# A change to a kernel

A Trainium2 kernel in Tile for eight cores. Each change is traced through the code before it is run; then its result is given, and at the end why.

## The inputs

From the reference program:

~~~python
kernel_name = 'mk_xattn_ffn_d1_seqx_r8_02c0a2'
~~~

The reference program's inputs, by name, type and shape, before any split over the cores:

~~~text
x: bfloat16 [4, 256, 128]
ctx_512: bfloat16 [4, 64, 64]
L0_xattn_Wk: bfloat16 [128, 128]
L0_xattn_bk: bfloat16 [128]
L0_xattn_Wq: bfloat16 [128, 128]
L0_xattn_bq: bfloat16 [128]
L0_xattn_Wv: bfloat16 [128, 128]
L0_xattn_bv: bfloat16 [128]
L0_xattn_Wck: bfloat16 [64, 128]
L0_xattn_bck: bfloat16 [128]
L0_xattn_Wcq: bfloat16 [128, 128]
L0_xattn_bcq: bfloat16 [128]
L0_xattn_Wcv: bfloat16 [64, 128]
L0_xattn_bcv: bfloat16 [128]
L0_xattn_Wp: bfloat16 [128, 128]
L0_xattn_bp: bfloat16 [128]
L0_ffn_Wr: bfloat16 [128, 32]
L0_ffn_br: bfloat16 [32]
L0_ffn_Wg_s: bfloat16 [128, 64]
L0_ffn_bg_s: bfloat16 [64]
L0_ffn_Wu_s: bfloat16 [128, 64]
L0_ffn_bu_s: bfloat16 [64]
L0_ffn_Wd_s: bfloat16 [64, 128]
L0_ffn_bd_s: bfloat16 [128]
L0_ffn_Wg: bfloat16 [32, 128, 64]
L0_ffn_bg: bfloat16 [32, 64]
L0_ffn_Wu: bfloat16 [32, 128, 64]
L0_ffn_bu: bfloat16 [32, 64]
L0_ffn_Wd: bfloat16 [32, 64, 128]
L0_ffn_bd: bfloat16 [32, 128]
~~~

## The kernel

This version passes the check below.

~~~python
import ml_dtypes
import numpy as np
from concourse import bass, mybir
from concourse.libnrt import PhysicalAddress, get_dma_mask_from_physical
from concourse.replica_groups import logical_to_physical_core_id
ACT = mybir.ActivationFunctionType
ALU = mybir.AluOpType
AX = mybir.AxisListType
BF = mybir.dt.bfloat16
F32 = mybir.dt.float32
NE = 8
EPS = 1e-5
P_ = "L0_xattn_"
F_ = "L0_ffn_"
def input_shard_spec():
    batch = ("core_a", "core_b")
    return {"x": (batch, None, None), "ctx_512": (batch, None, None)}
def parity_table():
    t = np.zeros((8, 128, 320), np.float32)
    for r in range(8):
        a = r % 2
        t[r, :, 0:128] = np.eye(128) * (1 - a)
        t[r, :, 128:256] = np.eye(128) * a
        pp, q = np.arange(64)[:, None], np.arange(64)[None, :]
        t[r, 0:64, 256:320] = pp <= q
        t[r, 64:128, 256:320] = pp <= q - (1 - a)
    return t.astype(ml_dtypes.bfloat16)
def static_table():
    t = np.zeros((128, 132), np.float32)
    t[:, 0:128] = np.eye(128)
    for hh in range(4):
        t[:, 128 + hh] = (np.arange(128) % 32) // 8 == hh
    return t.astype(ml_dtypes.bfloat16)
def chunk_table():
    return np.kron(np.eye(16), np.ones((1, 128))).astype(ml_dtypes.bfloat16)
def kernel(tc, ins, outs):
    nc = tc.nc
    PE, V, A, G, SP = nc.tensor, nc.vector, nc.scalar, nc.gpsimd, nc.sync
    out = outs[0]
    ptab = nc.inline_tensor(parity_table(), name="ptab")
    stab = nc.inline_tensor(static_table(), name="stab")
    ctab = nc.inline_tensor(chunk_table(), name="ctab")
    X, F = (lambda n: ins[P_ + n]), (lambda n: ins[F_ + n])
    with (
        tc.sbuf_pool(name="w", bufs=1) as wp,
        tc.psum_pool(name="ps", bufs=3) as ps,
        tc.psum_pool(name="pm", bufs=1) as pm,
        tc.manual_schedule(),
    ):
        def sb(shape, name, dt=BF):
            return wp.tile(shape, dt, name=name)
        def load(eng, src, shape, name):
            t = sb(shape, name)
            eng.dma_start(out=t[:], in_=src)
            return t
        def mm(o, l, r, start=True, stop=True, **kw):
            return PE.matmul(o, lhsT=l, rhs=r, start=start, stop=stop, **kw)
        def stile(name):
            return ps.tile([128, 1024], F32, name=name, tag="s")
        x_sb = load(SP, ins["x"][0].rearrange("(p a) c -> p a c", a=2), [128, 2, 128], "x_sb")
        A.preload_act_table_set("natural_log_exp_and_others")
        ctx = load(A, ins["ctx_512"][0], [64, 64], "ctx")
        wck = load(A, X("Wck")[:, :], [64, 128], "wck")
        wq = load(A, X("Wq")[:, :], [128, 128], "wq")
        wk = load(A, X("Wk")[:, :], [128, 128], "wk")
        wcq = load(A, X("Wcq")[:, :], [128, 128], "wcq")
        st = load(G, stab[:, :], [128, 132], "st")
        pid = SP.partition_id()
        ct = load(SP, ptab[bass.ds(pid, 1), :, :].rearrange("o p f -> p (o f)"), [128, 320], "ct")
        rows = sb([1, 1184], "rows")
        R = {}
        off = 0
        for n, k in [(P_ + "bq", 128), (P_ + "bk", 128), (P_ + "bcq", 128), (P_ + "bck", 128),
                     (P_ + "bv", 128), (P_ + "bcv", 128), (P_ + "bp", 128),
                     (F_ + "br", 32), (F_ + "bg_s", 64), (F_ + "bu_s", 64), (F_ + "bd_s", 128)]:
            R[n] = rows[:, off : off + k]
            off += k
        def load_row(n):
            G.dma_start(out=R[n], in_=ins[n].rearrange("(o n) -> o n", o=1))
        for n in ("bq", "bk", "bcq", "bck", "bv", "bcv"):
            load_row(P_ + n)
        wv = load(SP, X("Wv")[:, :], [128, 128], "wv")
        wcv = load(SP, X("Wcv")[:, :], [64, 128], "wcv")
        wpj = load(SP, X("Wp")[:, :], [128, 128], "wpj")
        wg = load(SP, F("Wg").rearrange("e c i -> c e i"), [128, 32, 64], "wg")
        wu = load(SP, F("Wu").rearrange("e c i -> c e i"), [128, 32, 64], "wu")
        wr = load(SP, F("Wr")[:, :], [128, 32], "wr")
        wgs = load(SP, F("Wg_s")[:, :], [128, 64], "wgs")
        wus = load(SP, F("Wu_s")[:, :], [128, 64], "wus")
        wd = load(SP, F("Wd").rearrange("e i c -> (e i) c").rearrange("(p k) c -> p k c", k=16), [128, 16, 128], "wd")
        wds = load(SP, F("Wd_s")[:, :], [64, 128], "wds")
        bgu = sb([128, 2, 16], "bgu")
        for z, n in enumerate(("bg", "bu")):
            G.dma_start(out=bgu[:, z, :], in_=F(n).rearrange("e i -> (e i)").rearrange("(p k) -> p k", k=16))
        s16 = load(G, ctab[:, :], [16, 2048], "s16")
        load_row(P_ + "bp")
        for n in ("br", "bg_s", "bu_s", "bd_s"):
            load_row(F_ + n)
        bd4 = sb([128, 128], "bd4")
        G.dma_start(out=bd4[:], in_=F("bd")[:, :].unsqueeze(1).to_broadcast([32, 4, 128]))
        G.tensor_scalar(bd4[:], bd4[:], 0.25, None, op0=ALU.mult)
        ident = st[:, 0:128]
        hm = st[:, 128:132]
        S0, S1 = ct[:, 0:128], ct[:, 128:256]
        mask = ct[:, 256:320]
        ones = sb([1, 256], "ones")
        V.memset(ones[:], 1.0)
        ones1 = ones[:, 0:128]
        epst = sb([128, 1], "epst", F32)
        V.memset(epst[:], EPS)
        P = sb([128, 16, 4, 64], "P")
        Pc = sb([128, 16, 64], "Pc")
        va = sb([128, 2, 16, 9], "va")
        vca = sb([128, 8, 2, 9], "vca")
        V.memset(va[:, :, :, 8:9], 1.0)
        V.memset(vca[:], 0.0)
        V.memset(vca[0:64, :, 0, 8:9], 1.0)
        V.memset(vca[64:128, :, 1, 8:9], 1.0)
        V.memset(P[:, :, 2, :], 0.0)
        st6 = sb([128, 2, 6], "st6", F32)
        mv = sb([128, 2, 2], "mv", F32)
        for a in range(2):
            V.bn_stats(st6[:, a, :], x_sb[:, a, :])
        for a in range(2):
            V.bn_aggr(mv[:, a, :], st6[:, a, :])
        lnv = sb([128, 2], "lnv", F32)
        rstd = sb([128, 2], "rstd", F32)
        A.activation(lnv[:], mv[:, :, 1], ACT.Ln, bias=epst[:])
        A.activation(rstd[:], lnv[:], ACT.Exp, scale=-0.5)
        ctp = pm.tile([64, 64], BF, name="ctp", tag="m")
        PE.transpose(ctp[:], ctx[:], ident[0:64, 0:64])
        ctxT = sb([64, 2, 64], "ctxT")
        V.tensor_copy(ctxT[:], ctp[:].unsqueeze(1).to_broadcast([64, 2, 64]))
        hmf = sb([128, 4], "hmf", F32)
        V.tensor_copy(hmf[:], hm)
        xn = sb([128, 2, 128], "xn")
        for a in range(2):
            V.tensor_scalar(xn[:, a, :], x_sb[:, a, :], mv[:, a, 0:1], rstd[:, a : a + 1], op0=ALU.subtract, op1=ALU.mult)
        pr1 = stile("pr1")
        pr2 = stile("pr2")
        qp, kp = pr1[:, 0:128], pr1[:, 512:768]
        qcp, vp = pr2[:, 0:128], pr2[:, 512:768]
        mm(qp, R[P_ + "bq"], ones1, True, False)
        mm(kp, R[P_ + "bk"], ones[:], True, False)
        mm(qcp, R[P_ + "bcq"], ones1, True, False)
        xtp = pm.tile([128, 2, 128], F32, name="xtp", tag="m")
        for o in range(2):
            mm(xtp[:, o, :], xn[:, 0, :], (S0, S1)[o], True, False)
            mm(xtp[:, o, :], xn[:, 1, :], (S1, S0)[o], False, True)
        xnT = sb([128, 2, 2, 64], "xnT")
        V.tensor_copy(xnT[:, :, 0, :], xtp[:, 0, :].rearrange("p (j q) -> p j q", j=2))
        A.copy(xnT[:, :, 1, :], xtp[:, 1, :].rearrange("p (j q) -> p j q", j=2))
        xq = xnT[:, :, 0, :]
        mm(qp, wq[:], xq, False, True)
        mm(kp, wk[:], xnT[:].rearrange("p a b c -> p (a b c)"), False, True)
        mm(qcp, wcq[:], xq, False, True)
        qbd = sb([128, 4, 128], "qbd")
        V.tensor_tensor(qbd[:, 0:3], qp.unsqueeze(1).to_broadcast([128, 3, 128]),
                        hm[:, 0:3].unsqueeze(2).to_broadcast([128, 3, 128]), op=ALU.mult)
        A.activation(qbd[:, 3, :], qp, ACT.Copy, scale=hmf[:, 3:4])
        kT = sb([128, 256], "kT")
        A.copy(kT[:], kp)
        qcT = sb([128, 128], "qcT")
        A.copy(qcT[:], qcp)
        kcp = pm.tile([128, 64], F32, name="kcp", tag="m")
        mm(kcp[:], R[P_ + "bck"], ones[:, 0:64], True, False)
        mm(kcp[:], wck[:], ctxT[:, 0, :], False, True)
        kcbd = sb([128, 4, 64], "kcbd")
        V.tensor_tensor(kcbd[:], kcp[:].unsqueeze(1).to_broadcast([128, 4, 64]),
                        hm.unsqueeze(2).to_broadcast([128, 4, 64]), op=ALU.mult)
        scale = float(np.float32(1.0 / np.sqrt(8)))
        def rows_of(g):
            return slice(32 * g, 32 * g + 32)
        def banks(tiles, g):
            return tiles[g // 2][:, 512 * (g % 2) : 512 * (g % 2) + 512].rearrange("p (h s q) -> p h s q", h=4, s=2)
        sA = [stile("sA0"), stile("sA1")]
        for g in range(4):
            mm(banks(sA, g)[:, :, 0, :], kT[rows_of(g), 0:128], qbd[rows_of(g), :, 0:64])
        for g in range(4):
            mm(banks(sA, g)[:, :, 1, :], kT[rows_of(g), 128:256], qbd[rows_of(g), :, 64:128])
        for j in range(2):
            mm(vp[:, 128 * j : 128 * j + 128], ones1, R[P_ + "bv"], True, False)
            mm(vp[:, 128 * j : 128 * j + 128], xnT[:, j, :, :].rearrange("p a b -> p (a b)"), wv[:], False, True)
        V.tensor_copy(va[:, :, :, 0:8], vp.rearrange("p (j h d) -> p j h d", j=2, h=16))
        vcp = pm.tile([128, 128], F32, name="vcp", tag="m")
        mm(vcp[:], ones1, R[P_ + "bcv"], True, False)
        mm(vcp[:], ctxT[:].rearrange("p a b -> p (a b)"), wcv[:], False, True)
        for half in range(2):
            pr = slice(64 * half, 64 * half + 64)
            V.tensor_copy(vca[pr, :, half, 0:8], vcp[pr, :].rearrange("p (j two d) -> p j two d", j=8, two=2)[:, :, half, :])
        def expp(t, half):
            A.activation(P[:, 8 * half : 8 * half + 8, 0:4:3, :],
                         t[:].rearrange("p (h s q) -> p h s q", h=8, s=2), ACT.Exp, scale=scale)
        for half in range(2):
            expp(sA[half], half)
            pv = P[:, 8 * half : 8 * half + 8, 0:4:3, :]
            V.tensor_tensor(pv, pv, mask.unsqueeze(1).unsqueeze(1).to_broadcast([128, 8, 2, 64]), op=ALU.mult)
        sB = [stile("sB0"), stile("sB1")]
        for half in range(2):
            for g in (2 * half, 2 * half + 1):
                mm(banks(sB, g)[:, :, 0, :], kT[rows_of(g), 0:128], qbd[rows_of(g), :, 64:128])
            for j in range(2):
                for g in (2 * half, 2 * half + 1):
                    mm(banks(sB, g)[:, 2 * j : 2 * j + 2, 1, :],
                       kcbd[rows_of(g), 2 * j : 2 * j + 2, :].rearrange("p a b -> p (a b)"), qcT[rows_of(g), :])
            sv = sB[half][:].rearrange("p (h s q) -> p h s q", h=8, s=2)
            hs = slice(8 * half, 8 * half + 8)
            A.activation(P[:, hs, 1, :], sv[:, :, 0, :], ACT.Exp, scale=scale)
            A.activation(Pc[:, hs, :], sv[:, :, 1, :], ACT.Exp, scale=scale)
        bank = pm.tile([128, 512], F32, name="bank", tag="x1")
        x1p, shg, shu, rp = bank[:, 0:128], bank[0:64, 128:256], bank[0:64, 256:384], bank[:, 384:512]
        def acc(o, l, r, start=False):
            mm(o, l, r, start, True, skip_group_check=True)
        acc(x1p, S0, x_sb[:, 0, :], True)
        acc(x1p, S1, x_sb[:, 1, :])
        acc(x1p, ones1, R[P_ + "bp"])
        ys = pm.tile([128, 2, 16, 9], F32, name="ys", tag="m")
        for h in range(16):
            acc(ys[:, 0, h, :], P[:, h, 2:4, :].rearrange("p a b -> p (a b)"), va[:, 1, h, :], h == 0)
        for half in range(2):
            for h in range(8 * half, 8 * half + 8):
                acc(ys[:, 0, h, :], P[:, h, 0:2, :].rearrange("p a b -> p (a b)"), va[:, 0, h, :])
            for pr in range(4 * half, 4 * half + 4):
                acc(ys[:, 1, 2 * pr : 2 * pr + 2, :].rearrange("p a b -> p (a b)"), Pc[:, 2 * pr : 2 * pr + 2, :].rearrange("p a b -> p (a b)"),
                    vca[:, pr, :, :].rearrange("p a b -> p (a b)"))
        rec = sb([128, 2, 16], "rec", F32)
        V.reciprocal(rec[:], ys[:, :, :, 8])
        yn = sb([128, 2, 16, 8], "yn")
        V.tensor_tensor(yn[:], ys[:, :, :, 0:8], rec[:].unsqueeze(3).to_broadcast([128, 2, 16, 8]), op=ALU.mult)
        ytp = pm.tile([128, 128], F32, name="ytp", tag="m")
        mm(ytp[:], yn[:, 0].rearrange("p a b -> p (a b)"), ident, True, False)
        mm(ytp[:], yn[:, 1].rearrange("p a b -> p (a b)"), ident, False, True)
        yT = sb([128, 128], "yT")
        V.tensor_copy(yT[:], ytp[:])
        acc(x1p, yT[:], wpj[:])
        s6 = sb([128, 6], "s6", F32)
        mv2 = sb([128, 2], "mv2", F32)
        V.bn_stats(s6[:], x1p)
        V.bn_aggr(mv2[:], s6[:])
        ln2 = sb([128, 1], "ln2", F32)
        rs2 = sb([128, 1], "rs2", F32)
        A.activation(ln2[:], mv2[:, 1:2], ACT.Ln, bias=epst[:])
        A.activation(rs2[:], ln2[:], ACT.Exp, scale=-0.5)
        A.preload_act_table_set("silu_and_others")
        btp = pm.tile([16, 2, 128], F32, name="btp", tag="m")
        bT = sb([16, 2, 128], "bT")
        for z in range(2):
            mm(btp[:, z, :], bgu[:, z, :], ident)
        V.tensor_copy(bT[:], btp[:])
        gu = []
        def gu_tile(c):
            t = stile("gu%d" % c)
            gu.append(t)
            for z in range(2):
                acc(t[:, 512 * z : 512 * z + 512], bT[:, z, :], s16[:, 512 * c : 512 * c + 512], True)
        for c in range(3):
            gu_tile(c)
        xn2 = sb([128, 128], "xn2")
        V.tensor_scalar(xn2[:], x1p, mv2[:, 0:1], rs2[:], op0=ALU.subtract, op1=ALU.mult)
        xt2 = pm.tile([128, 128], BF, name="xt2", tag="m")
        PE.transpose(xt2[:], xn2[:], ident)
        xT = sb([128, 128], "xT")
        V.tensor_copy(xT[:], xt2[:])
        lg = pm.tile([128, 32], F32, name="lg", tag="m")
        mm(lg[:], ones1, R[F_ + "br"], True, False)
        mm(lg[:], xT[:], wr[:], False, True)
        wgf = wg[:].rearrange("p e i -> p (e i)").rearrange("p (q k) -> p k q", k=16)
        wuf = wu[:].rearrange("p e i -> p (e i)").rearrange("p (q k) -> p k q", k=16)
        sil = sb([128, 16, 128], "sil")
        su = sb([128, 16, 128], "su")
        act = sb([128, 16, 128], "act")
        def fl(z, c):
            return z[:, 4 * c : 4 * c + 4, :].rearrange("p a b -> p (a b)")
        def gate_up(c):
            for z, w in enumerate((wgf, wuf)):
                for kk in range(4):
                    acc(gu[c][:, 512 * z + 128 * kk : 512 * z + 128 * kk + 128], w[:, 4 * c + kk, :], xT[:])
        def silu(c):
            A.activation(fl(sil, c), gu[c][:, 0:512], ACT.Silu)
        def su_mul(c):
            V.tensor_tensor(fl(su, c), fl(sil, c), gu[c][:, 512:1024], op=ALU.mult)
        th = sb([128, 32], "th", F32)
        A.activation(th[:], lg[:], ACT.Tanh, scale=0.5)
        top = sb([128, 8], "top", F32)
        V.max(top[:], lg[:])
        rest = sb([128, 32], "rest", F32)
        V.match_replace(rest[:], top[:], lg[:], -3.0e38)
        sel = sb([128, 32], "sel", F32)
        V.tensor_scalar(sel[:], rest[:], -1.0e38, None, op0=ALU.is_le)
        wun = sb([128, 32, 4], "wun")
        ssum = sb([128, 1], "ssum", F32)
        V.scalar_tensor_tensor(wun[:], th[:].unsqueeze(2).to_broadcast([128, 32, 4]), 1.0,
                               sel[:].unsqueeze(2).to_broadcast([128, 32, 4]), op0=ALU.add, op1=ALU.mult)
        gate_up(0)
        silu(0)
        gate_up(1)
        silu(1)
        wtp = pm.tile([128, 128], BF, name="wtp", tag="m")
        PE.transpose(wtp[:], wun[:].rearrange("p a b -> p (a b)"), ident)
        wbc = sb([128, 128], "wbc")
        V.tensor_copy(wbc[:], wtp[:])
        su_mul(0)
        def w_mul(c):
            V.tensor_tensor(act[:, 4 * c : 4 * c + 4, :], su[:, 4 * c : 4 * c + 4, :],
                            wbc[:].unsqueeze(1).to_broadcast([128, 4, 128]), op=ALU.mult)
        gate_up(2)
        silu(2)
        gu_tile(3)
        acc(shg, R[F_ + "bg_s"], ones1)
        acc(shg, wgs[:], xT[:])
        acc(shu, R[F_ + "bu_s"], ones1)
        acc(shu, wus[:], xT[:])
        gate_up(3)
        w_mul(0)
        su_mul(1)
        w_mul(1)
        ssil = sb([64, 128], "ssil")
        A.activation(ssil[:], shg, ACT.Silu)
        silu(3)
        sact = sb([64, 128], "sact")
        V.tensor_tensor(sact[:], ssil[:], shu, op=ALU.mult)
        acc(x1p, ones1, R[F_ + "bd_s"])
        acc(x1p, sact[:], wds[:])
        base = sb([128, 128], "base", F32)
        A.copy(base[:], x1p)
        acc(rp, wbc[:], bd4[:])
        def down(c):
            for k in range(4 * c, 4 * c + 4):
                acc(rp, act[:, k, :], wd[:, k, :])
        down(0)
        down(1)
        su_mul(2)
        w_mul(2)
        down(2)
        rinv = sb([128, 1], "rinv", F32)
        V.reduce_sum(ssum[:], wun[:, :, 0], axis=AX.X)
        V.tensor_scalar(ssum[:], ssum[:], 2e-9, None, op0=ALU.add)
        V.reciprocal(rinv[:], ssum[:])
        su_mul(3)
        w_mul(3)
        down(3)
        fin = sb([128, 128], "fin")
        V.scalar_tensor_tensor(fin[:], rp, rinv[:], base[:], op0=ALU.mult, op1=ALU.add)
        every = sb([128, 8, 128], "every")
        G.memset(every[:], 0.0)
        with tc.collective(replica_groups=[list(range(8))], shared_outs=[every[:]], sems=1) as cc:
            (recv,) = cc.sems
            for arm in tc.SwitchCoreId([mybir.EngineType.Pool]):
                me = arm.logical % 8
                root = logical_to_physical_core_id(arm.logical - me, arm.node_id_4)
                pa = PhysicalAddress.from_phys(root, node_id=arm.node_id_4)
                full = get_dma_mask_from_physical(arm.pa.phys, root)
                bits = [b for b in range(16) if full >> b & 1]
                cc.remote_dma(every[:, me, :], fin[:], remote_sem=recv, pid=pa.pnc, routing_id=pa.rid,
                              dma_engine_mask=sum(1 << b for b in bits[:NE]))
                if me == 0:
                    cc.wait_inc(recv, 8 * NE, acquire=[every[:]])
        SP.dma_start(out=out.rearrange("b (p a) c -> p b (a c)", a=2),
                     in_=every[:].rearrange("p (b a) c -> p b (a c)", a=2))
~~~

## The check

Each version is built for the chip and then run in the instruction-level simulator with its race detector on. The run must end, and the outputs must be finite and agree with the reference within bounds. A version can fail by a data race, a semaphore race, a deadlock, NaN or inf, wrong values, a read of memory that it has not written, or a refusal by the build. The simulator fills memory that was never written with NaN and refuses most reads of bytes that still belong to an earlier tile. Tile gives a tile its slot at its first write; tiles of one tag take their slots in the order in which the code first writes them, while other ready work may be reordered; a deadlock over slots is found when the kernel is built.

## Change 1, to the kernel above

~~~diff
--- before.py
+++ after.py
@@ -32,7 +32,12 @@
         t[:, 128 + hh] = (np.arange(128) % 32) // 8 == hh
     return t.astype(ml_dtypes.bfloat16)
 def chunk_table():
-    return np.kron(np.eye(16), np.ones((1, 128))).astype(ml_dtypes.bfloat16)
+    t = np.zeros((128, 2, 4, 128), np.float32)
+    for c in range(4):
+        for z in range(2):
+            for kk in range(4):
+                t[32 * (2 * (c % 2) + z) + 16 * z + 4 * c + kk, c // 2, kk, :] = 1
+    return t.reshape(128, 1024).astype(ml_dtypes.bfloat16)
 def kernel(tc, ins, outs):
     nc = tc.nc
     PE, V, A, G, SP = nc.tensor, nc.vector, nc.scalar, nc.gpsimd, nc.sync
@@ -43,30 +48,34 @@
     X, F = (lambda n: ins[P_ + n]), (lambda n: ins[F_ + n])
     with (
         tc.sbuf_pool(name="w", bufs=1) as wp,
-        tc.psum_pool(name="ps", bufs=3) as ps,
-        tc.psum_pool(name="pm", bufs=1) as pm,
+        tc.psum_pool(name="ps", bufs=1) as ps,
         tc.manual_schedule(),
     ):
         def sb(shape, name, dt=BF):
             return wp.tile(shape, dt, name=name)
+        def pt(bank, shape, name, dt=F32):
+            return ps.tile(shape, dt, name=name, offset=2048 * bank)
         def load(eng, src, shape, name):
             t = sb(shape, name)
             eng.dma_start(out=t[:], in_=src)
             return t
         def mm(o, l, r, start=True, stop=True, **kw):
             return PE.matmul(o, lhsT=l, rhs=r, start=start, stop=stop, **kw)
-        def stile(name):
-            return ps.tile([128, 1024], F32, name=name, tag="s")
+        def acc(o, l, r, start=False):
+            mm(o, l, r, start, True, skip_group_check=True)
         x_sb = load(SP, ins["x"][0].rearrange("(p a) c -> p a c", a=2), [128, 2, 128], "x_sb")
         A.preload_act_table_set("natural_log_exp_and_others")
-        ctx = load(A, ins["ctx_512"][0], [64, 64], "ctx")
-        wck = load(A, X("Wck")[:, :], [64, 128], "wck")
-        wq = load(A, X("Wq")[:, :], [128, 128], "wq")
-        wk = load(A, X("Wk")[:, :], [128, 128], "wk")
-        wcq = load(A, X("Wcq")[:, :], [128, 128], "wcq")
-        st = load(G, stab[:, :], [128, 132], "st")
-        pid = SP.partition_id()
-        ct = load(SP, ptab[bass.ds(pid, 1), :, :].rearrange("o p f -> p (o f)"), [128, 320], "ct")
+        pid = A.partition_id()
+        ct = load(A, ptab[bass.ds(pid, 1), :, :].rearrange("o p f -> p (o f)"), [128, 320], "ct")
+        wq = load(SP, X("Wq")[:, :], [128, 128], "wq")
+        wk = load(SP, X("Wk")[:, :], [128, 128], "wk")
+        st = load(SP, stab[:, :], [128, 132], "st")
+        wcq = load(SP, X("Wcq")[:, :], [128, 128], "wcq")
+        ctx = load(SP, ins["ctx_512"][0], [64, 64], "ctx")
+        wck = load(SP, X("Wck")[:, :], [64, 128], "wck")
+        wv = load(SP, X("Wv")[:, :], [128, 128], "wv")
+        wcv = load(SP, X("Wcv")[:, :], [64, 128], "wcv")
+        wpj = load(SP, X("Wp")[:, :], [128, 128], "wpj")
         rows = sb([1, 1184], "rows")
         R = {}
         off = 0
@@ -77,27 +86,26 @@
             off += k
         def load_row(n):
             G.dma_start(out=R[n], in_=ins[n].rearrange("(o n) -> o n", o=1))
-        for n in ("bq", "bk", "bcq", "bck", "bv", "bcv"):
+        for n in ("bq", "bk", "bcq", "bck", "bv", "bcv", "bp"):
             load_row(P_ + n)
-        wv = load(SP, X("Wv")[:, :], [128, 128], "wv")
-        wcv = load(SP, X("Wcv")[:, :], [64, 128], "wcv")
-        wpj = load(SP, X("Wp")[:, :], [128, 128], "wpj")
-        wg = load(SP, F("Wg").rearrange("e c i -> c e i"), [128, 32, 64], "wg")
-        wu = load(SP, F("Wu").rearrange("e c i -> c e i"), [128, 32, 64], "wu")
-        wr = load(SP, F("Wr")[:, :], [128, 32], "wr")
-        wgs = load(SP, F("Wg_s")[:, :], [128, 64], "wgs")
-        wus = load(SP, F("Wu_s")[:, :], [128, 64], "wus")
-        wd = load(SP, F("Wd").rearrange("e i c -> (e i) c").rearrange("(p k) c -> p k c", k=16), [128, 16, 128], "wd")
-        wds = load(SP, F("Wd_s")[:, :], [64, 128], "wds")
         bgu = sb([128, 2, 16], "bgu")
         for z, n in enumerate(("bg", "bu")):
             G.dma_start(out=bgu[:, z, :], in_=F(n).rearrange("e i -> (e i)").rearrange("(p k) -> p k", k=16))
-        s16 = load(G, ctab[:, :], [16, 2048], "s16")
-        load_row(P_ + "bp")
         for n in ("br", "bg_s", "bu_s", "bd_s"):
             load_row(F_ + n)
         bd4 = sb([128, 128], "bd4")
         G.dma_start(out=bd4[:], in_=F("bd")[:, :].unsqueeze(1).to_broadcast([32, 4, 128]))
+        s2 = load(SP, ctab[:, :], [128, 1024], "s2")
+        wg = sb([128, 32, 64], "wg")
+        wu = sb([128, 32, 64], "wu")
+        for t, n in ((wg, "Wg"), (wu, "Wu")):
+            for e in range(0, 32, 16):
+                SP.dma_start(out=t[:, e : e + 16, :], in_=F(n)[e : e + 16].rearrange("e c i -> c e i"))
+        wr = load(SP, F("Wr")[:, :], [128, 32], "wr")
+        wgs = load(SP, F("Wg_s")[:, :], [128, 64], "wgs")
+        wus = load(SP, F("Wu_s")[:, :], [128, 64], "wus")
+        wds = load(SP, F("Wd_s")[:, :], [64, 128], "wds")
+        wd = load(SP, F("Wd").rearrange("e i c -> (e i) c").rearrange("(p k) c -> p k c", k=16), [128, 16, 128], "wd")
         G.tensor_scalar(bd4[:], bd4[:], 0.25, None, op0=ALU.mult)
         ident = st[:, 0:128]
         hm = st[:, 128:132]
@@ -117,6 +125,8 @@
         V.memset(vca[0:64, :, 0, 8:9], 1.0)
         V.memset(vca[64:128, :, 1, 8:9], 1.0)
         V.memset(P[:, :, 2, :], 0.0)
+        every = sb([128, 8, 128], "every")
+        V.memset(every[:], 0.0)
         st6 = sb([128, 2, 6], "st6", F32)
         mv = sb([128, 2, 2], "mv", F32)
         for a in range(2):
@@ -127,143 +137,149 @@
         rstd = sb([128, 2], "rstd", F32)
         A.activation(lnv[:], mv[:, :, 1], ACT.Ln, bias=epst[:])
         A.activation(rstd[:], lnv[:], ACT.Exp, scale=-0.5)
-        ctp = pm.tile([64, 64], BF, name="ctp", tag="m")
-        PE.transpose(ctp[:], ctx[:], ident[0:64, 0:64])
-        ctxT = sb([64, 2, 64], "ctxT")
-        V.tensor_copy(ctxT[:], ctp[:].unsqueeze(1).to_broadcast([64, 2, 64]))
         hmf = sb([128, 4], "hmf", F32)
         V.tensor_copy(hmf[:], hm)
         xn = sb([128, 2, 128], "xn")
         for a in range(2):
             V.tensor_scalar(xn[:, a, :], x_sb[:, a, :], mv[:, a, 0:1], rstd[:, a : a + 1], op0=ALU.subtract, op1=ALU.mult)
-        pr1 = stile("pr1")
-        pr2 = stile("pr2")
-        qp, kp = pr1[:, 0:128], pr1[:, 512:768]
-        qcp, vp = pr2[:, 0:128], pr2[:, 512:768]
-        mm(qp, R[P_ + "bq"], ones1, True, False)
-        mm(kp, R[P_ + "bk"], ones[:], True, False)
-        mm(qcp, R[P_ + "bcq"], ones1, True, False)
-        xtp = pm.tile([128, 2, 128], F32, name="xtp", tag="m")
-        for o in range(2):
-            mm(xtp[:, o, :], xn[:, 0, :], (S0, S1)[o], True, False)
-            mm(xtp[:, o, :], xn[:, 1, :], (S1, S0)[o], False, True)
-        xnT = sb([128, 2, 2, 64], "xnT")
-        V.tensor_copy(xnT[:, :, 0, :], xtp[:, 0, :].rearrange("p (j q) -> p j q", j=2))
-        A.copy(xnT[:, :, 1, :], xtp[:, 1, :].rearrange("p (j q) -> p j q", j=2))
-        xq = xnT[:, :, 0, :]
-        mm(qp, wq[:], xq, False, True)
-        mm(kp, wk[:], xnT[:].rearrange("p a b c -> p (a b c)"), False, True)
-        mm(qcp, wcq[:], xq, False, True)
+        qp = pt(0, [128, 128], "qp")
+        kp = pt(1, [128, 2, 2, 64], "kp")
+        mm(qp[:], R[P_ + "bq"], ones1, True, False)
+        acc(kp[:].rearrange("p a b c -> p (a b c)"), R[P_ + "bk"], ones[:], True)
+        xop = pt(6, [128, 128], "xop")
+        xhp = pt(7, [128, 128], "xhp")
+        mm(xop[:], xn[:, 0, :], S0, True, False)
+        mm(xop[:], xn[:, 1, :], S1, False, True)
+        mm(xhp[:], xn[:, 0, :], S1, True, False)
+        mm(xhp[:], xn[:, 1, :], S0, False, True)
+        xo = sb([128, 128], "xo")
+        xh = sb([128, 128], "xh")
+        V.tensor_copy(xo[:], xop[:])
+        A.copy(xh[:], xhp[:])
+        mm(qp[:], wq[:], xo[:], False, True)
+        qcp = pt(6, [128, 128], "qcp")
+        acc(kp[:, :, 0, :], wk[:], xo[:])
+        acc(kp[:, :, 1, :], wk[:], xh[:])
+        mm(qcp[:], R[P_ + "bcq"], ones1, True, False)
+        mm(qcp[:], wcq[:], xo[:], False, True)
         qbd = sb([128, 4, 128], "qbd")
-        V.tensor_tensor(qbd[:, 0:3], qp.unsqueeze(1).to_broadcast([128, 3, 128]),
-                        hm[:, 0:3].unsqueeze(2).to_broadcast([128, 3, 128]), op=ALU.mult)
-        A.activation(qbd[:, 3, :], qp, ACT.Copy, scale=hmf[:, 3:4])
+        V.tensor_tensor(qbd[:], qp[:].unsqueeze(1).to_broadcast([128, 4, 128]),
+                        hm.unsqueeze(2).to_broadcast([128, 4, 128]), op=ALU.mult)
         kT = sb([128, 256], "kT")
-        A.copy(kT[:], kp)
+        A.copy(kT[:], kp[:].rearrange("p a b c -> p (a b c)"))
         qcT = sb([128, 128], "qcT")
-        A.copy(qcT[:], qcp)
-        kcp = pm.tile([128, 64], F32, name="kcp", tag="m")
+        A.copy(qcT[:], qcp[:])
+        ctp = pt(5, [64, 64], "ctp", BF)
+        PE.transpose(ctp[:], ctx[:], ident[0:64, 0:64])
+        ctxT = sb([64, 2, 64], "ctxT")
+        A.copy(ctxT[:], ctp[:].unsqueeze(1).to_broadcast([64, 2, 64]))
+        kcp = pt(7, [128, 64], "kcp")
+        scale = float(np.float32(1.0 / np.sqrt(8)))
+        def rows_of(g):
+            return slice(32 * g, 32 * g + 32)
+        def banks(tiles, g):
+            return tiles[g // 2][:, 512 * (g % 2) : 512 * (g % 2) + 512].rearrange("p (h s q) -> p h s q", h=4, s=2)
+        sA = [pt(2, [128, 1024], "sA0"), pt(4, [128, 1024], "sA1")]
+        for g in range(4):
+            mm(banks(sA, g)[:, :, 0, :], kT[rows_of(g), 0:128], qbd[rows_of(g), :, 0:64])
+        for g in range(4):
+            mm(banks(sA, g)[:, :, 1, :], kT[rows_of(g), 128:256], qbd[rows_of(g), :, 64:128])
         mm(kcp[:], R[P_ + "bck"], ones[:, 0:64], True, False)
         mm(kcp[:], wck[:], ctxT[:, 0, :], False, True)
         kcbd = sb([128, 4, 64], "kcbd")
         V.tensor_tensor(kcbd[:], kcp[:].unsqueeze(1).to_broadcast([128, 4, 64]),
                         hm.unsqueeze(2).to_broadcast([128, 4, 64]), op=ALU.mult)
-        scale = float(np.float32(1.0 / np.sqrt(8)))
-        def rows_of(g):
-            return slice(32 * g, 32 * g + 32)
-        def banks(tiles, g):
-            return tiles[g // 2][:, 512 * (g % 2) : 512 * (g % 2) + 512].rearrange("p (h s q) -> p h s q", h=4, s=2)
-        sA = [stile("sA0"), stile("sA1")]
-        for g in range(4):
-            mm(banks(sA, g)[:, :, 0, :], kT[rows_of(g), 0:128], qbd[rows_of(g), :, 0:64])
-        for g in range(4):
-            mm(banks(sA, g)[:, :, 1, :], kT[rows_of(g), 128:256], qbd[rows_of(g), :, 64:128])
+        sB = [pt(0, [128, 1024], "sB0"), pt(2, [128, 1024], "sB1")]
+        vp = pt(6, [128, 256], "vp")
         for j in range(2):
-            mm(vp[:, 128 * j : 128 * j + 128], ones1, R[P_ + "bv"], True, False)
-            mm(vp[:, 128 * j : 128 * j + 128], xnT[:, j, :, :].rearrange("p a b -> p (a b)"), wv[:], False, True)
-        V.tensor_copy(va[:, :, :, 0:8], vp.rearrange("p (j h d) -> p j h d", j=2, h=16))
-        vcp = pm.tile([128, 128], F32, name="vcp", tag="m")
-        mm(vcp[:], ones1, R[P_ + "bcv"], True, False)
-        mm(vcp[:], ctxT[:].rearrange("p a b -> p (a b)"), wcv[:], False, True)
-        for half in range(2):
-            pr = slice(64 * half, 64 * half + 64)
-            V.tensor_copy(vca[pr, :, half, 0:8], vcp[pr, :].rearrange("p (j two d) -> p j two d", j=8, two=2)[:, :, half, :])
-        def expp(t, half):
-            A.activation(P[:, 8 * half : 8 * half + 8, 0:4:3, :],
-                         t[:].rearrange("p (h s q) -> p h s q", h=8, s=2), ACT.Exp, scale=scale)
-        for half in range(2):
-            expp(sA[half], half)
-            pv = P[:, 8 * half : 8 * half + 8, 0:4:3, :]
-            V.tensor_tensor(pv, pv, mask.unsqueeze(1).unsqueeze(1).to_broadcast([128, 8, 2, 64]), op=ALU.mult)
-        sB = [stile("sB0"), stile("sB1")]
-        for half in range(2):
+            js = slice(64 * j, 64 * j + 64)
+            v = vp[:, 128 * j : 128 * j + 128]
+            acc(v, ones1, R[P_ + "bv"], j == 0)
+            acc(v[0:64], xo[:, js], wv[:])
+            acc(v[64:128], xh[:, js], wv[:])
+        V.tensor_copy(va[:, :, :, 0:8], vp[:].rearrange("p (j h d) -> p j h d", j=2, h=16))
+        def scores_b(half):
             for g in (2 * half, 2 * half + 1):
                 mm(banks(sB, g)[:, :, 0, :], kT[rows_of(g), 0:128], qbd[rows_of(g), :, 64:128])
             for j in range(2):
                 for g in (2 * half, 2 * half + 1):
                     mm(banks(sB, g)[:, 2 * j : 2 * j + 2, 1, :],
                        kcbd[rows_of(g), 2 * j : 2 * j + 2, :].rearrange("p a b -> p (a b)"), qcT[rows_of(g), :])
+        scores_b(0)
+        vcp = pt(7, [128, 128], "vcp")
+        mm(vcp[:], ones1, R[P_ + "bcv"], True, False)
+        mm(vcp[:], ctxT[:].rearrange("p a b -> p (a b)"), wcv[:], False, True)
+        for half in range(2):
+            A.activation(P[:, 8 * half : 8 * half + 8, 0:4:3, :],
+                         sA[half][:].rearrange("p (h s q) -> p h s q", h=8, s=2), ACT.Exp, scale=scale)
+        pv = P[:, 0:8, 0:4:3, :]
+        V.tensor_tensor(pv, pv, mask.unsqueeze(1).unsqueeze(1).to_broadcast([128, 8, 2, 64]), op=ALU.mult)
+        for half in range(2):
+            pr = slice(64 * half, 64 * half + 64)
+            V.tensor_copy(vca[pr, :, half, 0:8], vcp[pr, :].rearrange("p (j two d) -> p j two d", j=8, two=2)[:, :, half, :])
+        pv = P[:, 8:16, 0:4:3, :]
+        V.tensor_tensor(pv, pv, mask.unsqueeze(1).unsqueeze(1).to_broadcast([128, 8, 2, 64]), op=ALU.mult)
+        scores_b(1)
+        for half in range(2):
             sv = sB[half][:].rearrange("p (h s q) -> p h s q", h=8, s=2)
             hs = slice(8 * half, 8 * half + 8)
             A.activation(P[:, hs, 1, :], sv[:, :, 0, :], ACT.Exp, scale=scale)
             A.activation(Pc[:, hs, :], sv[:, :, 1, :], ACT.Exp, scale=scale)
-        bank = pm.tile([128, 512], F32, name="bank", tag="x1")
-        x1p, shg, shu, rp = bank[:, 0:128], bank[0:64, 128:256], bank[0:64, 256:384], bank[:, 384:512]
-        def acc(o, l, r, start=False):
-            mm(o, l, r, start, True, skip_group_check=True)
-        acc(x1p, S0, x_sb[:, 0, :], True)
-        acc(x1p, S1, x_sb[:, 1, :])
-        acc(x1p, ones1, R[P_ + "bp"])
-        ys = pm.tile([128, 2, 16, 9], F32, name="ys", tag="m")
+        bg4 = sb([128, 4, 32], "bg4")
+        V.tensor_copy(bg4[:], bgu[:].rearrange("p z k -> p (z k)").unsqueeze(1).to_broadcast([128, 4, 32]))
+        btp = pt(4, [128, 128], "btp")
+        mm(btp[:], bg4[:].rearrange("p a b -> p (a b)"), ident)
+        bT = sb([128, 128], "bT")
+        V.tensor_copy(bT[:], btp[:])
+        x1p = pt(7, [128, 128], "x1p")
+        acc(x1p[:], S0, x_sb[:, 0, :], True)
+        acc(x1p[:], S1, x_sb[:, 1, :])
+        acc(x1p[:], ones1, R[P_ + "bp"])
+        ys = pt(6, [128, 2, 16, 9], "ys")
         for h in range(16):
             acc(ys[:, 0, h, :], P[:, h, 2:4, :].rearrange("p a b -> p (a b)"), va[:, 1, h, :], h == 0)
         for half in range(2):
             for h in range(8 * half, 8 * half + 8):
                 acc(ys[:, 0, h, :], P[:, h, 0:2, :].rearrange("p a b -> p (a b)"), va[:, 0, h, :])
             for pr in range(4 * half, 4 * half + 4):
-                acc(ys[:, 1, 2 * pr : 2 * pr + 2, :].rearrange("p a b -> p (a b)"), Pc[:, 2 * pr : 2 * pr + 2, :].rearrange("p a b -> p (a b)"),
+                acc(ys[:, 1, 2 * pr : 2 * pr + 2, :].rearrange("p a b -> p (a b)"),
+                    Pc[:, 2 * pr : 2 * pr + 2, :].rearrange("p a b -> p (a b)"),
                     vca[:, pr, :, :].rearrange("p a b -> p (a b)"))
         rec = sb([128, 2, 16], "rec", F32)
         V.reciprocal(rec[:], ys[:, :, :, 8])
         yn = sb([128, 2, 16, 8], "yn")
         V.tensor_tensor(yn[:], ys[:, :, :, 0:8], rec[:].unsqueeze(3).to_broadcast([128, 2, 16, 8]), op=ALU.mult)
-        ytp = pm.tile([128, 128], F32, name="ytp", tag="m")
+        gp, up = {}, {}
+        def bias(cs):
+            for c in cs:
+                gp[c] = pt((4, 2, 0, 4)[c], [128, 512], "g%d" % c)
+                up[c] = pt((5, 3, 1, 5)[c], [128, 512], "u%d" % c)
+                for z, t in enumerate((gp[c], up[c])):
+                    r = 2 * (c % 2) + z
+                    acc(t[:], bT[32 * r : 32 * r + 32, :], s2[32 * r : 32 * r + 32, 512 * (c // 2) : 512 * (c // 2) + 512], True)
+        bias((0, 1))
+        ytp = pt(6, [128, 128], "ytp")
         mm(ytp[:], yn[:, 0].rearrange("p a b -> p (a b)"), ident, True, False)
         mm(ytp[:], yn[:, 1].rearrange("p a b -> p (a b)"), ident, False, True)
         yT = sb([128, 128], "yT")
         V.tensor_copy(yT[:], ytp[:])
-        acc(x1p, yT[:], wpj[:])
+        acc(x1p[:], yT[:], wpj[:])
+        bias((2,))
         s6 = sb([128, 6], "s6", F32)
         mv2 = sb([128, 2], "mv2", F32)
-        V.bn_stats(s6[:], x1p)
+        V.bn_stats(s6[:], x1p[:])
         V.bn_aggr(mv2[:], s6[:])
         ln2 = sb([128, 1], "ln2", F32)
         rs2 = sb([128, 1], "rs2", F32)
         A.activation(ln2[:], mv2[:, 1:2], ACT.Ln, bias=epst[:])
         A.activation(rs2[:], ln2[:], ACT.Exp, scale=-0.5)
         A.preload_act_table_set("silu_and_others")
-        btp = pm.tile([16, 2, 128], F32, name="btp", tag="m")
-        bT = sb([16, 2, 128], "bT")
-        for z in range(2):
-            mm(btp[:, z, :], bgu[:, z, :], ident)
-        V.tensor_copy(bT[:], btp[:])
-        gu = []
-        def gu_tile(c):
-            t = stile("gu%d" % c)
-            gu.append(t)
-            for z in range(2):
-                acc(t[:, 512 * z : 512 * z + 512], bT[:, z, :], s16[:, 512 * c : 512 * c + 512], True)
-        for c in range(3):
-            gu_tile(c)
         xn2 = sb([128, 128], "xn2")
-        V.tensor_scalar(xn2[:], x1p, mv2[:, 0:1], rs2[:], op0=ALU.subtract, op1=ALU.mult)
-        xt2 = pm.tile([128, 128], BF, name="xt2", tag="m")
+        V.tensor_scalar(xn2[:], x1p[:], mv2[:, 0:1], rs2[:], op0=ALU.subtract, op1=ALU.mult)
+        xt2 = pt(6, [128, 128], "xt2", BF)
         PE.transpose(xt2[:], xn2[:], ident)
         xT = sb([128, 128], "xT")
         V.tensor_copy(xT[:], xt2[:])
-        lg = pm.tile([128, 32], F32, name="lg", tag="m")
-        mm(lg[:], ones1, R[F_ + "br"], True, False)
-        mm(lg[:], xT[:], wr[:], False, True)
         wgf = wg[:].rearrange("p e i -> p (e i)").rearrange("p (q k) -> p k q", k=16)
         wuf = wu[:].rearrange("p e i -> p (e i)").rearrange("p (q k) -> p k q", k=16)
         sil = sb([128, 16, 128], "sil")
@@ -271,16 +287,27 @@
         act = sb([128, 16, 128], "act")
         def fl(z, c):
             return z[:, 4 * c : 4 * c + 4, :].rearrange("p a b -> p (a b)")
-        def gate_up(c):
-            for z, w in enumerate((wgf, wuf)):
-                for kk in range(4):
-                    acc(gu[c][:, 512 * z + 128 * kk : 512 * z + 128 * kk + 128], w[:, 4 * c + kk, :], xT[:])
+        def gate(c):
+            for kk in range(4):
+                acc(gp[c][:, 128 * kk : 128 * kk + 128], wgf[:, 4 * c + kk, :], xT[:])
+        def upp(c):
+            for kk in range(4):
+                acc(up[c][:, 128 * kk : 128 * kk + 128], wuf[:, 4 * c + kk, :], xT[:])
         def silu(c):
-            A.activation(fl(sil, c), gu[c][:, 0:512], ACT.Silu)
+            A.activation(fl(sil, c), gp[c][:], ACT.Silu)
         def su_mul(c):
-            V.tensor_tensor(fl(su, c), fl(sil, c), gu[c][:, 512:1024], op=ALU.mult)
+            V.tensor_tensor(fl(su, c), fl(sil, c), up[c][:], op=ALU.mult)
+        lg = pt(6, [128, 32], "lg")
+        mm(lg[:], ones1, R[F_ + "br"], True, False)
+        mm(lg[:], xT[:], wr[:], False, True)
+        gate(0)
+        upp(0)
+        gate(1)
+        upp(1)
         th = sb([128, 32], "th", F32)
         A.activation(th[:], lg[:], ACT.Tanh, scale=0.5)
+        silu(0)
+        silu(1)
         top = sb([128, 8], "top", F32)
         V.max(top[:], lg[:])
         rest = sb([128, 32], "rest", F32)
@@ -291,58 +318,56 @@
         ssum = sb([128, 1], "ssum", F32)
         V.scalar_tensor_tensor(wun[:], th[:].unsqueeze(2).to_broadcast([128, 32, 4]), 1.0,
                                sel[:].unsqueeze(2).to_broadcast([128, 32, 4]), op0=ALU.add, op1=ALU.mult)
-        gate_up(0)
-        silu(0)
-        gate_up(1)
-        silu(1)
-        wtp = pm.tile([128, 128], BF, name="wtp", tag="m")
+        wtp = pt(6, [128, 128], "wtp", BF)
         PE.transpose(wtp[:], wun[:].rearrange("p a b -> p (a b)"), ident)
+        gate(2)
+        upp(2)
+        silu(2)
+        su_mul(0)
         wbc = sb([128, 128], "wbc")
         V.tensor_copy(wbc[:], wtp[:])
-        su_mul(0)
         def w_mul(c):
             V.tensor_tensor(act[:, 4 * c : 4 * c + 4, :], su[:, 4 * c : 4 * c + 4, :],
                             wbc[:].unsqueeze(1).to_broadcast([128, 4, 128]), op=ALU.mult)
-        gate_up(2)
-        silu(2)
-        gu_tile(3)
-        acc(shg, R[F_ + "bg_s"], ones1)
-        acc(shg, wgs[:], xT[:])
-        acc(shu, R[F_ + "bu_s"], ones1)
-        acc(shu, wus[:], xT[:])
-        gate_up(3)
+        bias((3,))
+        shp = pt(6, [64, 256], "shp")
+        acc(shp[:, 0:128], R[F_ + "bg_s"], ones1, True)
+        acc(shp[:, 128:256], R[F_ + "bu_s"], ones1)
+        gate(3)
+        upp(3)
+        acc(shp[:, 0:128], wgs[:], xT[:])
+        acc(shp[:, 128:256], wus[:], xT[:])
         w_mul(0)
         su_mul(1)
         w_mul(1)
+        su_mul(2)
+        w_mul(2)
+        silu(3)
         ssil = sb([64, 128], "ssil")
-        A.activation(ssil[:], shg, ACT.Silu)
-        silu(3)
+        A.activation(ssil[:], shp[:, 0:128], ACT.Silu)
         sact = sb([64, 128], "sact")
-        V.tensor_tensor(sact[:], ssil[:], shu, op=ALU.mult)
-        acc(x1p, ones1, R[F_ + "bd_s"])
-        acc(x1p, sact[:], wds[:])
+        V.tensor_tensor(sact[:], ssil[:], shp[:, 128:256], op=ALU.mult)
+        acc(x1p[:], ones1, R[F_ + "bd_s"])
+        acc(x1p[:], sact[:], wds[:])
         base = sb([128, 128], "base", F32)
-        A.copy(base[:], x1p)
-        acc(rp, wbc[:], bd4[:])
+        A.copy(base[:], x1p[:])
+        rp = pt(6, [128, 128], "rp")
+        acc(rp[:], wbc[:], bd4[:], True)
         def down(c):
             for k in range(4 * c, 4 * c + 4):
-                acc(rp, act[:, k, :], wd[:, k, :])
+                acc(rp[:], act[:, k, :], wd[:, k, :])
         down(0)
         down(1)
-        su_mul(2)
-        w_mul(2)
         down(2)
+        su_mul(3)
+        w_mul(3)
+        down(3)
         rinv = sb([128, 1], "rinv", F32)
         V.reduce_sum(ssum[:], wun[:, :, 0], axis=AX.X)
         V.tensor_scalar(ssum[:], ssum[:], 2e-9, None, op0=ALU.add)
         V.reciprocal(rinv[:], ssum[:])
-        su_mul(3)
-        w_mul(3)
-        down(3)
         fin = sb([128, 128], "fin")
-        V.scalar_tensor_tensor(fin[:], rp, rinv[:], base[:], op0=ALU.mult, op1=ALU.add)
-        every = sb([128, 8, 128], "every")
-        G.memset(every[:], 0.0)
+        V.scalar_tensor_tensor(fin[:], rp[:], rinv[:], base[:], op0=ALU.mult, op1=ALU.add)
         with tc.collective(replica_groups=[list(range(8))], shared_outs=[every[:]], sems=1) as cc:
             (recv,) = cc.sems
             for arm in tc.SwitchCoreId([mybir.EngineType.Pool]):
~~~

### Trace

1. The diff, in order.
 - `chunk_table` becomes a [128, 1024] selector.
 - The two PSUM pools become one, with `pt(bank, ...)` placing each tile at `2048 * bank`; `acc` moves up.
 - Loads move queues: `ct` goes to A, most others to SP, and `wg`/`wu` load in halves. `s16` becomes `s2`.
 - `every` is zeroed by V, early.
 - `xnT` becomes `xo`/`xh`. `qp` sits in bank 0, `kp` in 1, `xop`/`qcp` in 6, `xhp`/`kcp` in 7, `ctp` in 5.
 - `sA` takes banks 2-5, `sB` banks 0-3, `vp` bank 6, `vcp` bank 7. `btp` takes bank 4 through the new `bg4`.
 - `x1p` holds bank 7; bank 6 carries `ys`, `ytp`, `xt2`, `lg`, `wtp`, `shp`, `rp` in turn.
 - `gu` splits into `gp` (banks 4, 2, 0, 4) and `up` (5, 3, 1, 5). The tail is reordered.

2. Selector arithmetic. `bg4` repeats (z k) four times, so `btp[32r+16z+k, q] = bgu[q, z, k]`. For c=0, z=0: r=0, rows 0..3 of the block are one in columns 128kk, giving `bgu[q,0,kk]`. For c=2, z=1: r=1, block row 16+8+kk, second half of the columns, giving `bgu[q,1,8+kk]`. For c=3, z=1: r=3, row 96+16+12+kk, at most 127. The pair (r, c//2) names one (c, z), so no foreign ones share the block. The old selector gave column 4c+kk too. Values agree.

3. Is `bias` legal on the array? K is 32 at partitions 32r for both operands, the same form as `rows_of(g)`. The skill page on PSUM warns that different row tiles must not write one bank at once. c=0 uses rows 0 and 32 into banks 4 and 5; c=1 rows 64 and 96 into banks 2 and 3; c=2 banks 0 and 1; c=3 banks 4 and 5. Within one `bias` call each bank gets one row tile, and the next writer there is a K=128 `gate` or `upp`, which needs that row group as well. For c=3 the earlier content of banks 4 and 5 has been read before the write. No overlap.

4. The key projection. `kp` is [128, 2, 2, 64] as (j, s, q). The bias starts the bank over 256 columns; `acc(kp[:, :, 0, :], wk[:], xo[:])` and its s=1 twin then add on columns whose bits are set. 2x64 output elements meet 128 moving columns, the pairing that the `qcT` scores also use. Flattened, the order is (j s q), as the old `xnT` gave, so `kT[:, 0:128]` remains chunk j=0. `xop = xn0·S0 + xn1·S1` and `xhp` with S1, S0 repeat the old loop over o.

5. `vp` is the risky accumulation: does j=1 lose its bias or inherit stale data? j=0 starts with `acc(v, ones1, R[P_ + "bv"], j == 0)`, M=128, clearing all four quadrants of bank 6. `v[0:64]` and `v[64:128]` then add on quadrants 0-1 and 2-3, columns 0..127, bits set. At j=1 no start is given; columns 128..255 have clear bits, so the bias overwrites, and the two halves add. The output at partition 64 with M=64 starts on a column tile. Row order is own tokens then other tokens, as before.

6. Other start flags. `shp`: the first `acc` clears quadrants 0-1 of bank 6, and the second bias finds columns 128..255 clear and overwrites; the weights add later. `rp` starts with `True`. `x1p` now has bank 7 to itself from its `True` onward, so nothing clears its bits between `yT` and `bd_s`. `ys` keeps `h == 0`. Each gate and up bank has its own start. All hold.

7. Lifetimes on bank 6, in PE order. `xop` is read by `V.tensor_copy(xo...)` before `qcp`; `qcp` by A into `qcT` before `vp`; `vp` by V into `va` before `ys`; `ys` by `rec` and `yn` before `ytp`; then `yT`, `xT`, then `lg` by tanh, `V.max` and `match_replace` before `wtp`; `wtp` by `wbc` before `shp`; `shp` by `ssil` and `sact` before `rp`. Every reader stands earlier in code than the next writer, and none waits on that writer.

8. Banks 0-5 and 7. `sB0` needs `qbd` and `kT` done; `sB1` needs the first Exp, which A issues with no need of `scores_b(1)`. `ctp` occupies bank 5 only until A writes `ctxT`, which A issues after `qcT` and before the Exps; `sA1` then waits on it. `btp` waits on the second Exp of `sA`. `gp[0]` waits on the `bT` copy; `up[0]` on the old `sA1`, already read. `gp[1]` and `gp[2]` wait on the `sB` Exps. On bank 7, `kcp` waits on `xh`, `vcp` on `kcbd`, `x1p` on the `vca` copies.

9. Could an in-order queue close a cycle? V after `qbd` meets `kcbd` (PE: `kcp`, after `sA`), `va`, mask 0, `vca`, mask 1, `bg4`, `bT`. PE issues `vp`, `scores_b(0)`, `vcp`, `scores_b(1)`, `btp` in turn; `scores_b(0)` needs only `kcbd`. In the tail `bias((3,))` needs `silu(0)` and `su_mul(0)`; A issues tanh, `silu(0)`, `silu(1)`, `silu(2)`, and V issues `wun`, `su_mul(0)`, `wbc`. `silu(2)` needs `gate(2)`, which precedes `bias((3,))`. V's `sact` needs `ssil`, which follows `silu(3)`, which needs `gate(3)`. `rp` needs `sact`; `down(3)` needs `w_mul(3)`, V work after `sact`. No edge points backward.

10. Bank collisions. `lg` is read by A and by V; both touch one tile, where the automatic same-bank ordering applies. `silu(c)` and `su_mul(c)` now read different banks. The placement by `offset` relies on the builder ordering overlapping tiles; its code is not printed.

11. Operands and loads. `A.copy` of the broadcast bf16 `ctp` is a PSUM read, and any dtype is readable. `V.tensor_tensor` for `qbd` has one PSUM input, `qp`, and `hm` in SBUF. `ct` on A uses A's own `pid`. The `wg` halves e=0 and e=16 cover 32 experts; no cast is added. `s2` shrinks to 2 KiB per partition from 4 KiB. `hmf` is written and unused, harmless.

12. `every` is zeroed by V before the collective, which names it in `shared_outs`; `fin` is still produced before `remote_dma`. The wait on `recv` is untouched.

13. No fault is found. The riskiest access is `vp`'s second group without a start; the line `acc(v, ones1, R[P_ + "bv"], j == 0)` closes it, since it cleared the entire bank on all quadrants. What remains is the unprinted handling of `offset`. The forecast is that the version passes.

Verdict before the run: it passes the check (chance of passing: 86 in 100).

### Result

The version passed the check.

## Why change 1 passed

A near version read memory that it had not written, or went out of bounds:

~~~text
concourse.bass_interp.WorkerFailure: Worker process crashed during simulation: 2 (exit code 1)
Worker 2 raised RuntimeError: Attempt to read data for sbuf tensor every_465 (id: 73) accessed memory that's uninitialized
~~~

From that version to this one:

~~~diff
--- before.py
+++ after.py
@@ -126,4 +126,6 @@
         V.memset(vca[64:128, :, 1, 8:9], 1.0)
         V.memset(P[:, :, 2, :], 0.0)
+        every = sb([128, 8, 128], "every")
+        V.memset(every[:], 0.0)
         st6 = sb([128, 2, 6], "st6", F32)
         mv = sb([128, 2, 2], "mv", F32)
@@ -367,5 +369,4 @@
         fin = sb([128, 128], "fin")
         V.scalar_tensor_tensor(fin[:], rp[:], rinv[:], base[:], op0=ALU.mult, op1=ALU.add)
-        every = sb([128, 8, 128], "every")
         with tc.collective(replica_groups=[list(range(8))], shared_outs=[every[:]], sems=1) as cc:
             (recv,) = cc.sems
~~~

The place that could most easily have broken is the receive buffer. Change 1 deletes `G.memset(every[:], 0.0)` beside the collective and replaces it far earlier with `V.memset(every[:], 0.0)`, directly after the `P` memset.

In the exchange each core sends `fin[:]` into slot `every[:, me, :]`, addressed by `root`. In the arms printed, only `if me == 0:` declares `cc.wait_inc(recv, 8 * NE, acquire=[every[:]])`. The closing `SP.dma_start` that reads all of `every[:]` stands outside the arms, so every core issues it. A core that is not the root thus reads a buffer in which no peer's rows arrive; the memset is what gives those bytes a value.

The near version shows this. It allocates `every` before the collective with no memset, and worker 2 stops on `every_465`, "accessed memory that's uninitialized". The only lines that differ are the allocation's place and `V.memset(every[:], 0.0)`. The message does not name the reading instruction; the closing store is the only printed read of `every`. The rule, that never-written memory may as a rule not be read, comes from the check and the message.

On the compute side, `vp`'s second group stays right because `acc(v, ones1, R[P_ + "bv"], j == 0)` clears the bits of the whole bank in all four quadrants, so at j=1 the bias overwrites, as the Trainium skill's PSUM page describes.

The trace in hindsight. The forecast was right, and step 5 decided the PSUM risk soundly. Step 12 saw that `every` is zeroed before the collective but did not say why the zeros matter: seven cores store slots that no peer fills.

Step 9 holds in "`rp` needs `sact`", though not as data: the first `rp` matmul reads `wbc` and `bd4`, but it follows the matmul on `sact` in PE order and reuses bank 6 from `shp`, which `sact` reads. Its "`scores_b(0)` needs only `kcbd`" holds only for V's work after `qbd`; the scores also read `qbd`, `kT` and `qcT`. Step 10's "now read different banks" is no change: the halves of each old `gu` tile, at columns 0 and 512, were already two banks.

Steps 7, 8 and 10 lean on the unprinted handling of `offset`; the pass settles that this build and simulator run accept it. It settles nothing about the chip.

To carry over. When a change moves or removes the memset of a collective's receive buffer, check which cores later read the whole buffer and whether, on each of them, remote writes or a local write cover every byte.
